# A change to a kernel

A Trainium2 kernel in raw Bass. Each change is traced through the code before it is run; then its result is given, and at the end why.

## The inputs

The reference program's inputs, by name, type and shape:

~~~text
x: float32 [8, 512, 512]
ctx_768: float32 [8, 77, 384]
L0_xattn_Wq: float32 [512, 512]
L0_xattn_Wk: float32 [384, 512]
L0_xattn_Wv: float32 [384, 512]
L0_xattn_Wo: float32 [512, 512]
L0_xattn_bo: float32 [512]
L0_ffn_clip_x: float32 [1]
L0_ffn_clip_down: float32 [1]
L0_ffn_w_gate: float32 [1408, 512]
L0_ffn_w_up: float32 [1408, 512]
L0_ffn_w_down: float32 [512, 1408]
~~~

## The kernel

This version passes the check below. Parts that the changes do not touch are left out, as marked.

~~~python
import concourse.bass as bass
from concourse import mybir
from contextlib import ExitStack
class Waits:
    def __init__(self, engine):
        self.engine, self.passed = engine, {}
    def wait_ge(self, sem, value):
        if value > self.passed.get(sem.name, 0):
            self.passed[sem.name] = value
            self.engine.wait_ge(sem, value)
def block_kernel(nc, x, xT, ctxT, Wq, Wk, Wv, Wo, bo, clip_x, clip_h, w_gate, w_up, w_down, out):
    f32, f32r, bf16 = mybir.dt.float32, mybir.dt.float32r, mybir.dt.bfloat16
    i8 = mybir.dt.int8
    ALU, ACT, AX = mybir.AluOpType, mybir.ActivationFunctionType, mybir.AxisListType
    NB, L, H, D, I = 8, 77, 8, 512, 1408
    NT, NI = 32, 11
    HL = H * L
    MAGIC = 12582912.0
    FLT_MAX = 3.4028234663852886e38
    EPS = 1e-5
    DEPTH = 6
    XR, UR, RR, SR = 9, 3, 4, 3
# ... lines 23 to 25 left out
    with ctx:
        def sb(stack, name, shape, dt=f32):
            return stack.enter_context(nc.sbuf_tensor(name, shape, dt))
        def dram(name, shape, dt):
            return nc.dram_tensor(name, shape, dt, kind="Internal").ap()
        def sem(name):
            return ctx.enter_context(nc.semaphore(name))
# ... lines 33 to 37 left out
        identF = sb(ctx, "identF", [128, 128])
        ones = sb(ctx, "ones", [128, 128])
        bob = sb(ctx, "bob", [128, D])
        sdb = sb(ctx, "sdb", [128, D])
# ... lines 42 to 75 left out
        setup = ExitStack()
        wkr = sb(setup, "wkr", [128, 3, D])
        ctr = sb(setup, "ctr", [128, 3, NB * L])
        wqr = sb(setup, "wqr", [128, 4, D])
        wks = sb(setup, "wks", [128, 2, 3, D], f32r)
        wor = sb(setup, "wor", [128, 4, D])
        wvr = sb(setup, "wvr", [128, 3, D])
# ... lines 83 to 88 left out
        P = sb(late, "P", [128, UR, HL])
        PN = sb(late, "PN", [128, 2, 640])
# ... lines 91 to 111 left out
        QO = ctx.enter_context(nc.psum_tensor("QO", [128, 1024], f32))
        SP = ctx.enter_context(nc.psum_tensor("SP", [128, 1024], f32))
        PTP = ctx.enter_context(nc.psum_tensor("PTP", [128, 1024], f32))
        WOP = ctx.enter_context(nc.psum_tensor("WOP", [128, 512], f32))
        MI = ctx.enter_context(nc.psum_tensor("MI", [128, 512], f32))
        ld_k = [sem(f"ld_k{k}") for k in range(3)]
        ld_k_rest = sem("ld_k_rest")
        ld_wq, ld_wv, ld_wo, ld_bo, ld_clip = [sem("ld_" + s) for s in ("wq", "wv", "wo", "bo", "clip")]
# ... lines 120 to 134 left out
        C_ONES, C_KST, C_MHALF, C_MAGIC, C_IDENT_F, C_VBD, C_PN = 1, 2, 3, 4, 6, 7, 8
        ct_hi, wk_hi, wq_hi, xT_hi, wv_hi, wo_hi = [sem(s) for s in ("ct_hi", "wk_hi", "wq_hi", "xT_hi", "wv_hi", "wo_hi")]
        ct_lo, wk_lo, wk_lo_pool, wv_lo, wo_lo = [sem(s) for s in ("ct_lo", "wk_lo", "wk_lo_pool", "wv_lo", "wo_lo")]
        wk_hi_dve, ct_first = sem("wk_hi_dve"), sem("ct_first")
        ws_sum, wq_sum, wq_c = sem("ws_sum"), sem("wq_sum"), sem("wq_c")
        wq_lo_pool, wq_lo_dve = sem("wq_lo_pool"), sem("wq_lo_dve")
# ... lines 141 to 155 left out
        G_COL, G_TOP, G_INV, G_DONE = 1, 2, 3, 4
# ... lines 157 to 162 left out
        def n2_f(b, tt):
            return n2b[:, b % 2, tt, :].rearrange("p (a c) -> p a c", a=2)
        def n2_i8(b, tt):
            return n2b[:, b % 2, tt, :].bitcast(i8).rearrange("p (a c) -> p a c", a=2)[:, :, 0:256]
        xT_banks = [WOP[:, :], MI[:, :], PTP[:, 512:1024], PTP[:, 0:512]]
        def xT_i8(k):
            return n2b[:, 0, k, :].bitcast(i8)[:, 0:512]
        top_bank = [SP[:, 512:640], MI[:, 0:128]]
        h0_i8 = sil[:, 2, :].bitcast(i8)[:, 0:512]
        def h_f(b, k0, k1):
            return h[:, b, k0:k1, :].rearrange("p k (a c) -> p (k a) c", a=2)
        def h_i8(b, k0, k1):
            return h[:, b, k0:k1, :].bitcast(i8).rearrange("p k (a c) -> p (k a) c", a=2)[:, :, 0:256]
# ... lines 176 to 190 left out
        k_banks = [QO[:, 0:512], QO[:, 512:1024], SP[:, 0:512], SP[:, 512:1024], PTP[:, 0:512], PTP[:, 512:1024],
                   MI[:, :], WOP[:, :]]
        down_bank = [QO[:, 0:512], QO[:, 512:1024], SP[:, 0:512], SP[:, 512:1024], PTP[:, 0:512], PTP[:, 512:1024],
                     WOP[:, :], MI[:, :]]
        def cols(t):
            return slice(t * 128, t * 128 + 128)
        def v_width(r):
            return min(128, NB * L - r * 128)
        def S_bank(n):
            return QO if n == 30 else SP
        def S4(n):
            return S_bank(n)[:, :].rearrange("p (a c) -> p a c", a=2)[:, :, 0:308].rearrange("p a (h l) -> p a h l", h=4)
        def P4(n):
            return P[:, n % UR, 0:HL].rearrange("p (a h l) -> p a h l", a=2, h=4)
        def P3(n):
            return P[:, n % UR, 0:HL].rearrange("p (h l) -> p h l", h=H)
        def PT_src(n):
            return (QO if n == 30 else PTP)[:, 0:640].rearrange("p (k c) -> p k c", k=5)
        def wo_bank(n):
            return {30: PTP[:, 0:512], 31: SP[:, 0:512]}.get(n, (WOP, MI)[n % 2][:, :])
        QO_USES = [("q", 0, m) for m in range(4)] + [("v", r) for r in range(4)]
        QO_USES += [("q", 1, m) for m in range(4)] + [("q", 2, 0)]
# ... lines 213 to 216 left out
        QO_AT = {use: k for k, use in enumerate(QO_USES)}
        def qo_bank(*use):
            k = QO_AT[use] % 2
            return QO[:, k * 512:k * 512 + 512]
        PV_ORDER = {b: (2, 3, 0, 1) if b < 7 else (0, 1, 2, 3) for b in range(NB)}
        def v_bank(r):
            return qo_bank("v", r) if r < 4 else MI[:, :]
        def v_place(r):
            return vst[:, r % 2] if r < 4 else x1[:, 2:4, :].bitcast(f32r)
        def pv_count(b, j):
            return 4 * b + PV_ORDER[b].index(j) + 1
        def pv_bank(b, j):
            return qo_bank("pv", b, j) if j < 2 else SP[:, (j - 2) * 512:(j - 2) * 512 + 512]
        LO_POOL = {0: (), 1: (1, 3), 2: (1, 3)}
        LO_DVE = {0: (0, 1, 2, 3), 1: (0, 2), 2: (0, 2)}
        for b_ in range(3, NB):
            LO_POOL[b_], LO_DVE[b_] = (0, 1, 2), (3,)
        def lo_pool_count(b):
            return sum(len(LO_POOL[i]) for i in range(b + 1))
        def lo_dve_count(b):
            return sum(len(LO_DVE[i]) for i in range(b + 1))
        BIAS_ORDER = [3, 0, 1, 2, *range(4, NT)]
        W_ORDER = [*range(22)]
        for at_, tile_ in ((4, 22), (8, 23), (12, 24), (16, 25)):
            W_ORDER.insert(at_, tile_)
        def w_row(i):
            r = W_ORDER[i]
            return (wg_v[r], 4) if r < 11 else (wu_v[r - 11], 4) if r < 22 else (wd_v[r - 22], NI)
        LATER = (0, 1, 2, 3, 4)
        GROUPS = [2, 3, 4, 5, 6, 7, 0, 1]
        H_AT = {b: b % DEPTH for b in range(2, 8)}
        H_AT[0], H_AT[1] = 2, 3
        LAST = [(7, slice(0, 320)), (3, slice(320, 512))]
        PARTS = {i: [(k, k + 1) for k in range(NI)] if i == 0 else [(0, 3), (3, 6), (6, 9), (9, 11)] for i in range(NB)}
        PART_MAJOR = 3
        def part(i, p):
            return p + 1 if i == 0 else NI + 4 * (i - 1) + p + 1
        def quant_at(b):
            return (0, 1, 3, 4) if b == 0 else (0, 2, 4, 6)
        def wait_qo_free(w, *use):
            before = QO_USES[QO_AT[use] - 2]
            if before[0] == "q":
                w.wait_ge(q_out, 4 * before[1] + before[2] + 1)
            elif before[0] == "v":
                w.wait_ge(v_lo, before[1] + 1)
            else:
                w.wait_ge(os_lo, pv_count(before[1], before[2]))
        def tensor_program(e):
            w = Waits(e)
            def three(ps, pairs):
                n = len(pairs)
                for i, (lh, ll, rh, rl) in enumerate(pairs):
                    e.matmul(ps, lh, rh, start=(i == 0), stop=False)
                    e.matmul(ps, lh, rl, start=False, stop=False)
                    mm = e.matmul(ps, ll, rh, start=False, stop=(i == n - 1))
                return mm
            def k_part(m, k, i):
                half, j = m // 4, m % 4
                return e.matmul(k_banks[m][:, 0:308], wks[:, int(i == 1), k, cols(j)],
                                cts[:, int(i == 2), k, half * 308:half * 308 + 308],
                                start=(k == 0 and i == 0), stop=(k == 2 and i == 1))
            def k_chunk(k):
                w.wait_ge(wk_hi_dve, 1)
                w.wait_ge(wk_hi, k)
                if k == 0:
                    w.wait_ge(ct_first, 1)
                    for m in range(4):
                        k_part(m, 0, 0)
                w.wait_ge(ct_hi, k + 1)
                for m in range(4 if k == 0 else 0, 7):
                    k_part(m, k, 0)
                w.wait_ge(ct_lo, k + 1)
                for m in range(7):
                    k_part(m, k, 2)
                if k < 2:
                    w.wait_ge(wk_lo, k + 1)
                else:
                    w.wait_ge(wk_lo_pool, 1)
                for m in range(7):
                    mm = k_part(m, k, 1)
                    if k == 2:
                        mm.then_inc(k_mm, 1)
            def k_last():
                w.wait_ge(wq_c, 4)
                for k in range(3):
                    for i in (0, 2, 1):
                        mm = k_part(7, k, i)
                mm.then_inc(k_mm, 1)
            def q_pairs(m):
                return [(wqs[:, 0, k, cols(m)], wqs[:, 1, k, cols(m)], xTs[:, 0, k, :], xTs[:, 1, k, :]) for k in range(4)]
            def q_first():
                pairs = [q_pairs(0), q_pairs(1)]
                banks = [qo_bank("q", 0, 0), qo_bank("q", 0, 1)]
                w.wait_ge(K_act, 2)
                def high(m, k):
                    w.wait_ge(wq_hi, k + 1)
                    w.wait_ge(xT_hi, k + 1)
                    return e.matmul(banks[m], pairs[m][k][0], pairs[m][k][2], start=(k == 0), stop=False)
                def weight_low(m, k):
                    if k < 3:
                        w.wait_ge(wq_lo_pool, k + 1)
                    else:
                        w.wait_ge(wq_lo_dve, 1)
                    return e.matmul(banks[m], pairs[m][k][1], pairs[m][k][2], start=False, stop=False)
                def input_low(m, k):
                    w.wait_ge(xT_lo_dve, k + 1)
                    return e.matmul(banks[m], pairs[m][k][0], pairs[m][k][3], start=False, stop=(k == 3))
                high(0, 0)
                weight_low(0, 0)
                input_low(0, 0)
                high(0, 1)
                w.wait_ge(K_act, 3)
                w.wait_ge(K_dve, 1)
                high(1, 0)
                weight_low(1, 0)
                input_low(1, 0)
                high(1, 1)
                for m in range(2):
                    weight_low(m, 1)
                for m in range(2):
                    high(m, 2)
                for m in range(2):
                    input_low(m, 1)
                for m in range(2):
                    high(m, 3)
# ... lines 342 to 349 left out
            def q_chunk(b, m):
                wait_qo_free(w, "q", b, m)
                w.wait_ge(xT_lo_pool, lo_pool_count(b))
                w.wait_ge(xT_lo_dve, lo_dve_count(b))
                bank, pairs = qo_bank("q", b, m), q_pairs(m)
                for k in range(4):
                    e.matmul(bank, pairs[k][0], pairs[k][2], start=(k == 0), stop=False)
                    e.matmul(bank, pairs[k][0], pairs[k][3], start=False, stop=False)
                    mm = e.matmul(bank, pairs[k][1], pairs[k][2], start=False, stop=(k == 3))
                    if m == 3 and k < 3:
                        mm.then_inc(xT_used, 1)
                mm.then_inc(q_mm, 1)
            def q_high(b, k0, k1):
                bank, pairs = qo_bank("q", b, 0), q_pairs(0)
                wait_qo_free(w, "q", b, 0)
                for k in range(k0, k1):
                    w.wait_ge(xT_hi, 4 * b + k + 1)
                    e.matmul(bank, pairs[k][0], pairs[k][2], start=(k == 0), stop=False)
                    e.matmul(bank, pairs[k][1], pairs[k][2], start=False, stop=False)
            def q_low(b):
                bank, pairs = qo_bank("q", b, 0), q_pairs(0)
                for k in range(4):
                    w.wait_ge(xT_lo_pool, lo_pool_count(b - 1) + sum(i <= k for i in LO_POOL[b]))
                    w.wait_ge(xT_lo_dve, lo_dve_count(b - 1) + sum(i <= k for i in LO_DVE[b]))
                    mm = e.matmul(bank, pairs[k][0], pairs[k][3], start=False, stop=(k == 3))
                mm.then_inc(q_mm, 1)
            def v_rows(r):
                n = v_width(r)
                ws = slice(r * 128, r * 128 + n)
                if r < 4:
                    wait_qo_free(w, "v", r)
                w.wait_ge(wv_lo, 3)
                three(v_bank(r)[0:n, :], [(cts[:, 0, k, ws], cts[:, 1, k, ws], wvs[:, 0, k, :], wvs[:, 1, k, :])
                                                for k in range(3)]).then_inc(v_mm, 1)
            def S_pairs(n, j0, j1):
                b, t = n // 4, n % 4
                for j in range(j0, j1):
                    at = (j // 2) * 512 + (j % 2) * 154
                    mm = e.matmul(S_bank(n)[:, at:at + 154], qs[:, b % 2, j, cols(t)], kst[:, b, j, :],
                                  start=(j % 2 == 0), stop=True, skip_group_check=True)
                return mm
            def S(n):
# ... lines 392 to 400 left out
                w.wait_ge(q_out, 4 * b + 4)
                if n == 30:
                    w.wait_ge(os_lo, pv_count(6, 0))
                    w.wait_ge(os_lo, pv_count(6, 1))
                else:
                    w.wait_ge(sm_sub, 60 if n == 31 else 2 * n)
                if t == 1 and b > 0:
                    w.wait_ge(os_lo, pv_count(b - 1, 2))
                    w.wait_ge(os_lo, pv_count(b - 1, 3))
                S_pairs(n, 0, 4).then_inc(S_mm, 1)
            def PT(n):
                w.wait_ge(sm_nrm, 2 * n + 2)
                if n == 30:
                    w.wait_ge(sm_sub, 62)
                else:
                    w.wait_ge(PT_lo, 30 if n == 31 else n)
                w.wait_ge(const, C_PN)
                for k in range(5):
                    mm = e.transpose(PT_src(n)[:, k, :], PN[:, n % 2, cols(k)], identF[:, :])
                mm.then_inc(PT_mm, 1)
            def PV_rest(b):
                w.wait_ge(PT_lo, 4 * b + 4)
                w.wait_ge(ld_vb, 192 * (b + 1))
                if b < 7:
                    wait_qo_free(w, "pv", b, 0)
                    wait_qo_free(w, "pv", b, 1)
                w.wait_ge(sm_sub, 2 * min(4 * b + 5, NT))
                for i, (hv, hp) in enumerate(((0, 0), (0, 1), (1, 0))):
                    for j in range(4):
                        q = slice(32 * j, 32 * j + 32)
                        e.matmul(pv_bank(b, j), vbd[q, hv, 4, :], pts[q, hp, 4, :], start=(i == 0), stop=False)
            def PV(b, j):
                bank = pv_bank(b, j)
                e.matmul(bank, vbd[:, 0, j, :], pts[:, 0, j, :], start=False, stop=False)
                e.matmul(bank, vbd[:, 0, j, :], pts[:, 1, j, :], start=False, stop=False)
                e.matmul(bank, vbd[:, 1, j, :], pts[:, 0, j, :], start=False, stop=True).then_inc(pv_mm, 1)
            def PV_all(b):
                PV_rest(b)
                for j in PV_ORDER[b]:
                    PV(b, j)
            def wo(n):
                b, t = n // 4, n % 4
                w.wait_ge(wo_lo, 4)
                if n == 1:
                    w.wait_ge(v_lo, 5)
                if n == 30:
                    w.wait_ge(PT_lo, 32)
                elif n == 31:
                    w.wait_ge(os_lo, pv_count(7, 2))
                else:
                    w.wait_ge(x1_, n - 1)
                for j in range(4):
                    w.wait_ge(os_lo, pv_count(b, j) if b == 7 else pv_count(b, 1))
                    e.matmul(wo_bank(n), os_[:, 0, j, cols(t)], wos[:, 0, j, :], start=(j == 0), stop=False)
                    e.matmul(wo_bank(n), os_[:, 0, j, cols(t)], wos[:, 1, j, :], start=False, stop=False)
                    mm = e.matmul(wo_bank(n), os_[:, 1, j, cols(t)], wos[:, 0, j, :], start=False, stop=(j == 3))
                mm.then_inc(wo_mm, 1)
            def keep_clock(n, bank):
                for _ in range(n):
                    e.matmul(bank[:, 0:128], ones[:, :], ones[:, :], start=True, stop=True)
            w.wait_ge(const, C_ONES)
            for _ in range(12):
                e.matmul(WOP[:, 0:128], ones[:, :], ones[:, :], start=True, stop=True)
            k_chunk(0)
            k_chunk(1)
            w.wait_ge(ws_sum, 3)
            e.matmul(WOP[:, :], ones[:, :], wsum[0], start=True, stop=True).then_inc(wq_sum, 1)
            k_chunk(2)
            k_last()
            q_first()
            for m in range(2, 4):
                q_chunk(0, m)
            S(0)
            v_rows(0)
            v_rows(1)
            S(1)
            v_rows(2)
            PT(0)
            v_rows(3)
            q_high(1, 0, 4)
            q_low(1)
            S(2)
            q_chunk(1, 1)
            PT(1)
            S(3)
            q_chunk(1, 2)
            q_chunk(1, 3)
            q_high(2, 0, 2)
            PT(2)
            S(4)
            q_high(2, 2, 4)
            q_low(2)
            PT(3)
            v_rows(4)
            for b in range(1, 7):
                s = 4 * b
                if b > 1:
                    wo(s - 5)
                PV_all(b - 1)
                PT(s)
                S(s + 1)
                q_chunk(b + 1, 1)
                S(s + 2)
                wo(s - 4)
                PT(s + 1)
                S(s + 3)
                q_chunk(b + 1, 2)
                q_chunk(b + 1, 3)
                wo(s - 3)
                PT(s + 2)
                S(s + 4)
                wo(s - 2)
                PT(s + 3)
                if b + 2 < NB:
                    q_high(b + 2, 0, 4)
                    q_low(b + 2)
            wo(23)
            PV_all(6)
            PT(28)
            S(29)
            S(30)
            wo(24)
            S(31)
            wo(25)
# ... lines 525 to 534 left out
            for r in range(4):
                mm = e.matmul(QO[:, 512 + r * 128:640 + r * 128], ones[:, :], wraw[:, 0, cols(r)], start=True, stop=True)
            mm.then_inc(sd_mm, 1)
            for k in range(4):
# ... lines 539 to 544 left out
            w.wait_ge(g_, G_COL)
            e.matmul(top_bank[0], gcol[:, 0:1].broadcast_to([128, 128]), identF[:, :], start=True, stop=True).then_inc(g_mm, 1)
            keep_clock(8, QO)
            def first_two():
# ... lines 549 to 556 left out
                for bank, c, done in four:
                    w.wait_ge(xq_T_dve, 2)
                    e.matmul(bank, wgu_v[:, 2, cols(c)], nT[:, 0, :, 2, :], start=False, stop=False)
                    w.wait_ge(xq_T_act, 2)
                    e.matmul(bank, wgu_v[:, 3, cols(c)], nT[:, 0, :, 3, :], start=False, stop=True).then_inc(done, 1)
            def ffn(b, ic):
                n = b * NI + ic
# ... lines 564 to 576 left out
            def ffn_last(half):
                n = NB * NI - 1
                at = (n % 2) * 512
                if half:
                    w.wait_ge(silu, n - 1)
                    w.wait_ge(h_, n - 1)
                gp = QO[:, at:at + 256] if half else PTP[:, 0:256]
                up = SP[:, at:at + 256] if half else PTP[:, 512:768]
                for ps, col, done in ((gp, NI - 1, gate_mm), (up, 2 * NI - 1, up_mm)):
                    for k in range(4):
                        mm = e.matmul(ps, wgu_v[:, k, cols(col)], nT[:, 1, 2 * half:2 * half + 2, k, :], start=(k == 0),
                                      stop=(k == 3))
                    mm.then_inc(done, 1)
            first_two()
            for b in range(NB):
                for ic in range(2 if b == 0 else 0, NI - 1 if b == NB - 1 else NI):
                    ffn(b, ic)
            ffn_last(0)
            ffn_last(1)
            keep_clock(6, WOP)
            w.wait_ge(g_, G_DONE + G_COL)
            e.matmul(top_bank[1], gcol[:, 1:2].broadcast_to([128, 128]), identF[:, :], start=True, stop=True).then_inc(g_mm, 1)
            keep_clock(5, WOP)
            def down_part(i, tt, p):
                m = 4 * i + tt
                k0, k1 = PARTS[i][p]
                w.wait_ge(h_q, 1 if (i, p) == (0, 0) and tt < 2 else part(i, p) + 1)
                w.wait_ge(ld_wd, 16)
                w.wait_ge(o_m, m - 7)
                w.wait_ge(g_, G_DONE + G_INV)
                for k in range(k0, k1):
                    mm = e.matmul(down_bank[m % 8], hq[:, i % 2, k, cols(tt)], wd[:, k, :], start=(k == 0), stop=(k == NI - 1))
                if k1 == NI:
                    mm.then_inc(dn_mm, 1)
            for i in range(PART_MAJOR):
                for p in range(len(PARTS[i])):
                    for tt in range(4):
                        down_part(i, tt, p)
            for i in range(PART_MAJOR, NB):
                for tt in range(3 if i == NB - 1 else 4):
                    for p in range(4):
                        down_part(i, tt, p)
            for bank, ws in LAST:
                ps = down_bank[bank]
                w.wait_ge(o_m, 24 if bank == 7 else 28)
                for k in range(NI):
                    mm = e.matmul(ps[:, ws], hq[:, 1, k, cols(3)], wd[:, k, ws], start=(k == 0), stop=(k == NI - 1))
                mm.then_inc(dn_mm, 1)
        def scalar_program(e):
            w = Waits(e)
            def copy(dst, src):
                return e.activation(dst, src, ACT.Copy)
            def split_k(k):
                if k == 0:
                    w.wait_ge(ld_k[0], 32)
                    copy(cts[:, 0, 0, 0:308], ctr[:, 0, 0:308]).then_inc(ct_first, 1)
                    w.wait_ge(ld_k_rest, 16)
                    copy(cts[:, 0, 0, 308:616], ctr[:, 0, 308:616]).then_inc(ct_hi, 1)
                    return
                w.wait_ge(ld_k[k], 32)
                copy(cts[:, 0, k, :], ctr[:, k, :]).then_inc(ct_hi, 1)
                copy(wks[:, 0, k, :], wkr[:, k, :]).then_inc(wk_hi, 1)
            def k_out(m, g):
                half, j = m // 4, m % 4
                w.wait_ge(k_mm, m + 1)
                w.wait_ge(const, C_KST)
                copy(kst[64 * g:64 * g + 64, 4 * half:4 * half + 4, j, L * g:L * g + L],
                     k_banks[m][64 * g:64 * g + 64, 0:308].rearrange("p (b l) -> p b l", b=4)).then_inc(K_act, 1)
            def q_copy(b, m):
                w.wait_ge(q_mm, 4 * b + m + 1)
                if b >= 2:
                    w.wait_ge(S_mm, 4 * (b - 2) + 4)
                w.wait_ge(ct_lo, 3)
                w.wait_ge(wq_lo_pool, 3)
                w.wait_ge(wq_lo_dve, 1)
                copy(qs[:, b % 2, m, :], qo_bank("q", b, m)).then_inc(q_out, 1)
            def split_hi(b, k):
                w.wait_ge(ld_xT, 16 * (b + 1))
                if k < 3:
                    w.wait_ge(xT_used, 3 * (b - 1) + k + 1)
                else:
                    w.wait_ge(q_mm, 4 * b)
                copy(xTs[:, 0, k, :], xTr[:, k, :]).then_inc(xT_hi, 1)
            def v_high(r):
                n = v_width(r)
                w.wait_ge(v_mm, r + 1)
                if r < 4:
                    w.wait_ge(st_v[r % 2], 16 * (r // 2))
                copy(v_place(r)[0:n, 0, :], v_bank(r)[0:n, :]).then_inc(v_hi, 1)
            def soft_exp(n):
                w.wait_ge(sm_sub, 2 * n + 2)
                w.wait_ge(r8_, 2 * n + 2)
                e.activation(P[:, n % UR, 0:HL], P[:, n % UR, 0:HL], ACT.Exp, scale=r8[:, n:n + 1]).then_inc(sm_exp, 1)
            def PT_high(n):
                b, t = n // 4, n % 4
                w.wait_ge(PT_mm, n + 1)
                w.wait_ge(pv_mm, 4 * b)
                w.wait_ge(wo_lo, 4)
                w.wait_ge(wv_lo, 3)
                copy(pts[:, 0, :, cols(t)], PT_src(n)).then_inc(PT_hi, 1)
            def PV_high(b):
                for j in PV_ORDER[b]:
                    w.wait_ge(pv_mm, pv_count(b, j))
                    w.wait_ge(wo_mm, 4 * b)
                    w.wait_ge(st_v[0], 32)
                    w.wait_ge(st_v[1], 32)
                    copy(os_[:, 0, j, :], pv_bank(b, j)).then_inc(os_hi, 1)
            def normed(n):
                k = n % RR
                w.wait_ge(mr2_, 3 * n + 2 if n == NT - 1 else 3 * n + 3)
                w.wait_ge(st_n2[k], 16 * (n // RR))
                w.wait_ge(amx_, n - RR + 1)
                e.activation(n2[:, k, :], x1[:, k, :], ACT.Identity, bias=mr2[:, n:n + 1],
                             scale=r2[:, n:n + 1]).then_inc(n2_act, 1)
            def w_round(i):
                v = wraw[:, i % 2, 0:w_row(i)[1] * 128]
                w.wait_ge(w_iv, 3 * i + 3)
                w.wait_ge(const, C_MAGIC)
                e.activation(v, v, ACT.Identity, bias=magic[:, :], scale=wiv[:, i:i + 1]).then_inc(w_y, 1)
            e.dma_start(wkr[:, 0, :], wk_v[0]).then_inc(ld_k[0], 16)
            e.dma_start(wkr[:, 1, :], wk_v[1]).then_inc(ld_k[1], 16)
            e.dma_start(wqr[:, 2:4, :], wq_v[:, 2:4, :]).then_inc(ld_wq, 16)
            e.dma_start(wkr[:, 2, :], wk_v[2]).then_inc(ld_k[2], 16)
            for k in range(3):
                split_k(k)
            for k in range(4):
# ... lines 703 to 706 left out
                w.wait_ge(wq_c, k + 1)
                copy(wqs[:, 0, k, :], wqr[:, k, :]).then_inc(wq_hi, 1)
                split_hi(0, k)
            for m in range(2, 8):
# ... lines 711 to 713 left out
            for k in range(3):
                w.wait_ge(ld_wv, 16)
                copy(wvs[:, 0, k, :], wvr[:, k, :]).then_inc(wv_hi, 1)
            q_copy(0, 2)
            w.wait_ge(ld_wo, 16)
            for k in range(4):
                copy(wos[:, 0, k, :], wor[:, k, :]).then_inc(wo_hi, 1)
            q_copy(0, 3)
            for k in range(4):
# ... lines 723 to 795 left out
            for j in PV_ORDER[7]:
                w.wait_ge(pv_mm, pv_count(7, j))
                w.wait_ge(wo_mm, 28)
                copy(os_[:, 0, j, :], pv_bank(7, j)).then_inc(os_hi, 1)
            normed(25)
            normed(26)
# ... lines 802 to 806 left out
            for n in range(27, NT - 1):
                normed(n)
            w.wait_ge(sg_e, 1)
            w.wait_ge(sg_, 3)
            e.activation(warm[:, :], sge[0:1, :], ACT.Silu)
            w.wait_ge(sd_mm, 1)
            copy(sdb[:, :], QO[:, 512:1024]).then_inc(sdb_, 1)
            normed(NT - 1)
            def inverse(which):
                w.wait_ge(g_, which * G_DONE + G_INV)
                w.wait_ge(sg_, 3)
                e.activation(g2[:, which, 1:2], rtop[:, which:which + 1], ACT.Identity,
                             scale=k127[:, which:which + 1]).then_inc(gi_, 1)
            def quant_y(b, tt):
                w.wait_ge(ld_n2b[b % 2][tt], 16 * (b // 2 + 1))
                w.wait_ge(gi_, 1)
                e.activation(n2_i8(b, tt), n2_f(b, tt), ACT.Identity, scale=g2[:, 0, 1:2]).then_inc(x_y, 1)
            def first_chunk(k):
                w.wait_ge(x_tr, 4)
                w.wait_ge(gi_, 1)
                e.activation(xT_i8(k), xT_banks[k], ACT.Identity, scale=g2[:, 0, 1:2]).then_inc(x_i_act, 1)
                w.wait_ge(x_i_act, k // 2 + 1)
                copy(nT[:, 0, :, k, :], xT_i8(k).rearrange("p (t c) -> p t c", t=4)).then_inc(xq_T_act, 1)
            def gate(b, ic):
                n = b * NI + ic
                w.wait_ge(gate_mm, n + 1)
                w.wait_ge(fsc_, 1)
                w.wait_ge(h_, n - SR + 1)
                e.activation(sil[:, n % SR, :], QO[:, (n % 2) * 512:(n % 2) * 512 + 512], ACT.Silu,
                             scale=fsc[:, ic:ic + 1]).then_inc(silu, 1)
            inverse(0)
            first_chunk(1)
            first_chunk(3)
            for b in range(NB):
                for ic in range(NI - 1 if b == NB - 1 else NI):
                    gate(b, ic)
                    if b + 1 < NB and ic in quant_at(b):
                        quant_y(b + 1, quant_at(b).index(ic))
            n = NB * NI - 1
            for half in range(2):
                at = (n % 2) * 512
                w.wait_ge(gate_mm, n + 1 + half)
                w.wait_ge(h_, n - SR + 1)
                e.activation(sil[:, n % SR, half * 256:half * 256 + 256], QO[:, at:at + 256] if half else PTP[:, 0:256],
                             ACT.Silu, scale=fsc[:, NI - 1:NI]).then_inc(silu, 1)
            inverse(1)
            for i in range(NB):
                for p, (k0, k1) in enumerate(PARTS[i]):
                    if (i, p) == (0, 0):
                        continue
                    b = GROUPS[i]
                    w.wait_ge(gi_, 2)
                    if b < 2:
                        w.wait_ge(ld_h[b][p], 16)
                    e.activation(h_i8(H_AT[b], k0, k1), h_f(H_AT[b], k0, k1), ACT.Identity,
                                 scale=g2[:, 1, 1:2]).then_inc(h_y, 1)
        def vector_program(e):
            w = Waits(e)
            def less(dst, a, b):
                return e.tensor_tensor(dst, a, b.bitcast(f32), ALU.subtract)
            def split_k(k):
                if k == 0:
                    w.wait_ge(ld_k[0], 32)
                    e.tensor_copy(wks[:, 0, 0, :], wkr[:, 0, :]).then_inc(wk_hi_dve, 1)
                w.wait_ge(ct_hi, k + 1)
                less(cts[:, 1, k, :], ctr[:, k, :], cts[:, 0, k, :]).then_inc(ct_lo, 1)
                if k < 2:
                    w.wait_ge(wk_hi_dve, 1)
                    w.wait_ge(wk_hi, k)
                    less(wks[:, 1, k, :], wkr[:, k, :], wks[:, 0, k, :]).then_inc(wk_lo, 1)
            def k_out(m):
                half, j = m // 4, m % 4
                w.wait_ge(k_mm, m + 1)
                w.wait_ge(const, C_KST)
                e.tensor_copy(kst[64:128, 4 * half:4 * half + 4, j, L:2 * L],
                              k_banks[m][64:128, 0:308].rearrange("p (b l) -> p b l", b=4)).then_inc(K_dve, 1)
            def split_lo(b, k):
                w.wait_ge(xT_hi, 4 * b + k + 1)
                less(xTs[:, 1, k, :], xTr[:, k, :], xTs[:, 0, k, :]).then_inc(xT_lo_dve, 1)
            def v_low(r):
                n = v_width(r)
                w.wait_ge(v_hi, r + 1)
                if r < 4:
                    w.wait_ge(st_v[r % 2], 16 * (r // 2))
                less(v_place(r)[0:n, 1, :], v_bank(r)[0:n, :], v_place(r)[0:n, 0, :]).then_inc(v_lo, 1)
            def soft_max(n):
                w.wait_ge(S_mm, n + 1)
                w.wait_ge(sm_sub, 2 * (n - 1))
                e.reduce_max(mx8[:, n % 2, :].rearrange("p (a h) -> p a h", a=2), S4(n), AX.X).then_inc(sm_sub, 1)
            def soft_sub(n):
                mb = mx8[:, n % 2, :].rearrange("p (a h) -> p a h", a=2).unsqueeze(3).broadcast_to([128, 2, 4, L])
                w.wait_ge(sm_sub, 2 * n + 1)
                w.wait_ge(sm_nrm, 2 * (n - UR + 1))
                w.wait_ge(wk_lo, 2)
                w.wait_ge(wk_lo_pool, 1)
                w.wait_ge(ct_lo, 3)
                e.tensor_tensor(P4(n), S4(n), mb, ALU.subtract).then_inc(sm_sub, 1)
            def soft_sum(n):
                w.wait_ge(sm_exp, n + 1)
                e.reduce_sum(sm8[:, n % 2, :], P3(n), AX.X).then_inc(sm_rec, 1)
            def soft_rec(n):
                w.wait_ge(sm_rec, 2 * n + 1)
                w.wait_ge(sm_nrm, 2 * (n - 1))
                e.reciprocal(rs8[:, n % 2, :], sm8[:, n % 2, :]).then_inc(sm_rec, 1)
            def PT_low(n):
                w.wait_ge(PT_hi, n + 1)
                less(pts[:, 1, :, cols(n % 4)], PT_src(n), pts[:, 0, :, cols(n % 4)]).then_inc(PT_lo, 1)
            def PV_low(b, *heads):
                for j in heads or PV_ORDER[b]:
                    w.wait_ge(os_hi, pv_count(b, j))
                    w.wait_ge(wo_mm, 4 * b)
                    w.wait_ge(wo_lo, 4)
                    less(os_[:, 1, j, :], pv_bank(b, j), os_[:, 0, j, :]).then_inc(os_lo, 1)
            def first_stats(n):
                w.wait_ge(ld_xn[n % XR], 16 * (n // XR + 1))
                e.bn_stats(out=bn1[:, n % 2, :], in_=xn[:, n % XR, :]).then_inc(ag1, 1)
            def first_aggr(n):
                w.wait_ge(ag1, 2 * n + 1)
                e.bn_aggr(out=mv1[:, n, :], in_=bn1[:, n % 2, :]).then_inc(ag1, 1)
            def residual(n):
                k = n % RR
                w.wait_ge(wo_mm, n + 1)
                w.wait_ge(xb, BIAS_ORDER.index(n) + 1)
                w.wait_ge(st_x1[k], 16 * (n // RR))
                w.wait_ge(n2_act, n - RR + 1)
                if n >= 2:
                    w.wait_ge(st_v[0], 48)
                e.tensor_tensor(x1[:, k, :], wo_bank(n), xn[:, n % XR, :], ALU.add).then_inc(x1_, 1)
            def residual_max(n):
                k = n % RR
                w.wait_ge(wo_mm, n + 1)
                w.wait_ge(xb, BIAS_ORDER.index(n) + 1)
                w.wait_ge(st_x1[k], 16 * (n // RR))
                w.wait_ge(n2_act, n - RR + 1)
                e.tensor_tensor_reduce(x1[:, k, :], wo_bank(n), xn[:, n % XR, :], 1.0, -FLT_MAX, ALU.add, ALU.max,
                                       ends[:, n - NT + 2, 0:1]).then_inc(x1_, 1)
            def row_min(n):
                w.wait_ge(x1_, n + 1)
                e.tensor_reduce(ends[:, n - NT + 2, 1:2], x1[:, n % RR, :], AX.X, ALU.min).then_inc(ends_, 1)
            def ends_normed(n):
                w.wait_ge(x1_, n + 1)
                w.wait_ge(ends_, n - NT + 3)
                w.wait_ge(ag2, 2 * n + 2)
                w.wait_ge(mr2_, 94)
                e.tensor_scalar(amx[:, 2 * n - NT + 2:2 * n - NT + 4], ends[:, n - NT + 2, :], mv2[:, n, 0:1], r2[:, n:n + 1],
                                ALU.subtract, ALU.mult).then_inc(amx_, 1)
            def second_stats(n):
                w.wait_ge(x1_, n + 1)
                e.bn_stats(out=bn2[:, n % 2, :], in_=x1[:, n % RR, :]).then_inc(ag2, 1)
            def second_aggr(n):
                w.wait_ge(ag2, 2 * n + 1)
                e.bn_aggr(out=mv2[:, n, :], in_=bn2[:, n % 2, :]).then_inc(ag2, 1)
            def largest(n):
                w.wait_ge(n2_act, n + 1)
                e.tensor_reduce(amx[:, n:n + 1], n2[:, n % RR, :], AX.X, ALU.max,
                                apply_absolute_value=True).then_inc(amx_, 1)
            def w_top(i):
                w.wait_ge(ld_w[i % 2], 16 * (i // 2 + 1))
                e.tensor_reduce(wmx[:, i:i + 1], wraw[:, i % 2, 0:w_row(i)[1] * 128], AX.X, ALU.max,
                                apply_absolute_value=True).then_inc(w_iv, 1)
            def w_scale(i):
                at = W_ORDER[i]
                w.wait_ge(w_iv, 3 * i + 1)
                e.tensor_scalar_mul(wsc[:, at:at + 1], wmx[:, i:i + 1], 1.0 / 127.0).then_inc(w_iv, 1)
            def w_inverse(i):
                at = W_ORDER[i]
                w.wait_ge(w_iv, 3 * i + 2)
                e.reciprocal(wiv[:, i:i + 1], wsc[:, at:at + 1]).then_inc(w_iv, 1)
# ... lines 975 to 982 left out
            for k in range(4):
                w.wait_ge(wq_sum, 1)
                e.scalar_tensor_tensor(out=wqr[:, k, :], in0=WOP[:, :], scalar=-1.0 / D, in1=wqr[:, k, :],
                                       op0=ALU.mult, op1=ALU.add).then_inc(wq_c, 1)
            k_out(1)
# ... lines 988 to 1184 left out
            def whole_scale(which, src):
                e.tensor_reduce(gcol[:, which:which + 1], src, AX.X, ALU.max, apply_absolute_value=True).then_inc(g_, 1)
                w.wait_ge(g_mm, which + 1)
                e.reduce_max(gtop[:, which:which + 1], top_bank[which], AX.X).then_inc(g_, 1)
                w.wait_ge(g_, which * G_DONE + G_TOP)
                w.wait_ge(sg_, 3)
                e.reciprocal(rtop[:, which:which + 1], gtop[:, which:which + 1]).then_inc(g_, 1)
            def scale_itself(which):
                w.wait_ge(g_, which * G_DONE + G_TOP)
                w.wait_ge(sg_, 2)
                e.tensor_scalar(g2[:, which, 0:1], gtop[:, which:which + 1], sg[:, which:which + 1], 1.0 / 127.0,
                                ALU.mult, ALU.mult).then_inc(g_, 1)
# ... lines 1197 to 1199 left out
            def first_chunk(k):
                w.wait_ge(x_tr, 4)
                w.wait_ge(g_, G_INV)
                e.tensor_scalar(xT_i8(k), xT_banks[k], rtop[:, 0:1], k127[:, 0:1], ALU.mult, ALU.mult).then_inc(x_i_dve, 1)
                w.wait_ge(x_i_dve, k // 2 + 1)
                e.tensor_copy(nT[:, 0, :, k, :], xT_i8(k).rearrange("p (t c) -> p t c", t=4)).then_inc(xq_T_dve, 1)
            def quant_x(b, tt):
                w.wait_ge(x_y, 4 * (b - 1) + tt + 1)
                if b > 1:
                    w.wait_ge(x_turn, 16 * (b - 1))
                e.tensor_copy(qb[:, tt, :].rearrange("p (a c) -> p a c", a=2), n2_i8(b, tt)).then_inc(x_q, 1)
# ... lines 1211 to 1223 left out
            def h_largest(n, hv):
                w.wait_ge(h_, n + 1)
                e.tensor_reduce(hmx[:, n:n + 1], hv, AX.X, ALU.max, apply_absolute_value=True).then_inc(hmx_, 1)
            first_chunk(0)
            first_chunk(2)
# ... lines 1229 to 1253 left out
            def quant_h(i, p):
                k0, k1 = PARTS[i][p]
                w.wait_ge(h_y, part(i, p) - 1)
                if i >= 2:
                    w.wait_ge(dn_mm, 4 * (i - 1))
                e.tensor_copy(hq[:, i % 2, k0:k1, :].rearrange("p k (a c) -> p (k a) c", a=2),
                              h_i8(H_AT[GROUPS[i]], k0, k1)).then_inc(h_q, 1)
            def down_out(i, tt):
                m = 4 * i + tt
                w.wait_ge(dn_mm, m + 1)
                w.wait_ge(sds, 1)
                w.wait_ge(st_o[m % 8], 16 * (m // 8))
                w.wait_ge(x_q, NT - 4)
                e.tensor_tensor(xo[:, m % 8, :], down_bank[m % 8], sdb[:, :], ALU.mult).then_inc(o_m, 1)
                if m == 30:
                    w.wait_ge(o_m, 31)
                    w.wait_ge(ld_x1b[0], 16)
                    e.tensor_tensor(xo[:, m % 8, :], xo[:, m % 8, :], sil[:, 0, :], ALU.add).then_inc(o_a, 1)
            def down_last(i):
                bank, ws = LAST[i]
                w.wait_ge(dn_mm, 32 + i)
                w.wait_ge(st_o[7], 48)
                e.tensor_tensor(xo[:, 7, ws], down_bank[bank][:, ws], sdb[:, ws], ALU.mult).then_inc(o_m, 1)
                w.wait_ge(o_m, 32 + i)
                w.wait_ge(ld_x1b[1], 16)
                e.tensor_tensor(xo[:, 7, ws], xo[:, 7, ws], sil[:, 1, ws], ALU.add).then_inc(o_a, 1)
# ... lines 1280 to 1304 left out
                    if tt == 2:
                        quant_h(i + 1, 3)
                    down_out(i, tt)
            for i in range(PART_MAJOR, NB):
                for tt in range(3 if i == NB - 1 else 4):
                    if i < NB - 1:
                        quant_h(i + 1, tt)
                    down_out(i, tt)
            for i in range(2):
                down_last(i)
        def gpsimd_program(e):
            w = Waits(e)
            def less(dst, a, b):
                return e.tensor_tensor(dst, a, b.bitcast(f32), ALU.subtract)
            def split_lo(b, *chunks):
                for k in chunks or LO_POOL[b]:
                    w.wait_ge(xT_hi, 4 * b + k + 1)
                    less(xTs[:, 1, k, :], xTr[:, k, :], xTs[:, 0, k, :]).then_inc(xT_lo_pool, 1)
            def first_scale(n):
                w.wait_ge(ag1, 2 * n + 2)
                e.tensor_scalar(va[:, n:n + 1], mv1[:, n, 1:2], EPS, 64.0, ALU.add, ALU.mult).then_inc(r8_, 1)
                w.wait_ge(r8_, 2 * n + 1)
                w.wait_ge(const, C_MHALF)
                e.tensor_tensor(r8[:, n:n + 1], va[:, n:n + 1], mhalf[:, :], ALU.pow).then_inc(r8_, 1)
            def first_bias(n):
                w.wait_ge(ag1, 2 * n + 1)
                w.wait_ge(ld_bo, 16)
                e.tensor_tensor(xn[:, n % XR, :], xn[:, n % XR, :], bob[:, :], ALU.add).then_inc(xb, 1)
            def soft_norm(n):
                w.wait_ge(sm_rec, 2 * n + 2)
                w.wait_ge(PT_mm, n - 1)
                w.wait_ge(const, C_PN)
                for at, l0, l1, pitch in ((0, 0, M0, 64), (512, M0, L, 16)):
                    to = PN[:, n % 2, at:at + H * pitch].rearrange("p (h l) -> p h l", h=H)[:, :, 0:l1 - l0]
                    rb = rs8[:, n % 2, :].unsqueeze(2).broadcast_to([128, H, l1 - l0])
                    e.tensor_tensor(to, P3(n)[:, :, l0:l1], rb, ALU.mult).then_inc(sm_nrm, 1)
            def second_scale(n):
                w.wait_ge(ag2, 2 * n + 2)
                at = 3 * n
                if n == NT - 1:
                    w.wait_ge(va31_, 1)
                else:
                    e.tensor_scalar(vb[:, n:n + 1], mv2[:, n, 1:2], EPS, 1.0, ALU.add, ALU.mult).then_inc(mr2_, 1)
                    at += 1
                    w.wait_ge(mr2_, at)
                e.tensor_tensor(r2[:, n:n + 1], vb[:, n:n + 1], mhalf[:, :], ALU.pow).then_inc(mr2_, 1)
                w.wait_ge(mr2_, at + 1)
                e.tensor_scalar(mr2[:, n:n + 1], mv2[:, n, 0:1], r2[:, n:n + 1], -1.0, ALU.mult, ALU.mult).then_inc(mr2_, 1)
            def w_integer(i):
                n = w_row(i)[1] * 128
                w.wait_ge(w_y, i + 1)
                w.wait_ge(st_w[i % 2], 16 * (i // 2))
                e.tensor_scalar(wint[:, i % 2, 0:n], wraw[:, i % 2, 0:n], -MAGIC, 1.0, ALU.add, ALU.mult).then_inc(w_int, 1)
            e.memset(ones[:, :], 1.0).then_inc(const, 1)
            e.memset(kst[:, :, :, :], 0.0).then_inc(const, 1)
            e.memset(mhalf[:, :], -0.5).then_inc(const, 1)
            e.memset(magic[:, :], MAGIC).then_inc(const, 1)
            e.memset(identF[:, :], 0.0).then_inc(const, 1)
            w.wait_ge(const, C_IDENT_F - 1)
            e.affine_select(out=identF[:, :], in_=identF[:, :], compare_op=ALU.not_equal, fill=1.0, base=0,
                            pattern=[[-1, 128]], channel_multiplier=1).then_inc(const, 1)
            w.wait_ge(wk_hi, 2)
            less(wks[:, 1, 2, :], wkr[:, 2, :], wks[:, 0, 2, :]).then_inc(wk_lo_pool, 1)
            for k in range(3):
                w.wait_ge(wq_hi, k + 1)
                less(wqs[:, 1, k, :], wqr[:, k, :], wqs[:, 0, k, :]).then_inc(wq_lo_pool, 1)
            first_scale(0)
            for k in range(4):
                w.wait_ge(wo_hi, k + 1)
                less(wos[:, 1, k, :], wor[:, k, :], wos[:, 0, k, :]).then_inc(wo_lo, 1)
            w.wait_ge(wo_lo, 4)
            w.wait_ge(wv_lo, 3)
            e.memset(vbd[:, :, :, :].bitcast(f32), 0.0).then_inc(const, 1)
            w.wait_ge(ct_lo, 3)
            w.wait_ge(wk_lo, 2)
            w.wait_ge(wk_lo_pool, 1)
            e.memset(PN[:, :, 512:640], 0.0).then_inc(const, 1)
            soft_norm(0)
            first_scale(1)
            first_scale(2)
            split_lo(1, 1)
            split_lo(1, 3)
            first_scale(3)
            soft_norm(1)
            first_bias(3)
            for n in range(3):
                first_bias(n)
            soft_norm(2)
            w_integer(0)
            first_scale(4)
            first_bias(4)
            soft_norm(3)
            split_lo(2)
            w_integer(1)
            soft_norm(4)
            w_integer(2)
            for n in (5, 6):
                first_scale(n)
            for n in (5, 6):
                first_bias(n)
            for b in range(1, 7):
                s = 4 * b
                if b > 1:
                    second_scale(s - 5)
                soft_norm(s + 1)
                first_scale(s + 3)
                w_integer(s - 1)
                first_bias(s + 3)
                for t in (1, 2, 3):
                    n = s + t
                    soft_norm(n + 1)
                    if t == 2 and b + 2 < NB:
                        split_lo(b + 2)
                    if n - 1 < 26:
                        w_integer(n - 1)
                    second_scale(n - 5)
                    first_scale(n + 3)
                    first_bias(n + 3)
            first_scale(31)
            second_scale(23)
            soft_norm(29)
            soft_norm(30)
            soft_norm(31)
# ... lines 1428 to 1440 left out
        def sync_program(e):
            w = Waits(e)
            def load_xT(b):
                if b:
                    w.wait_ge(xT_lo_pool, lo_pool_count(b - 1))
                    w.wait_ge(xT_lo_dve, lo_dve_count(b - 1))
                e.dma_start(xTr[:, :, :], xT_v[:, :, b * 512:(b + 1) * 512]).then_inc(ld_xT, 16)
            def load_xn(n):
                w.wait_ge(x1_, n - XR + 1)
                e.dma_start(xn[:, n % XR, :], x_v[n]).then_inc(ld_xn[n % XR], 16)
            def store_v(r):
                n = v_width(r)
                w.wait_ge(v_hi, r + 1)
                w.wait_ge(v_lo, r + 1)
                e.dma_start(vd[r * 128:r * 128 + n], v_place(r)[0:n].bitcast(f32)).then_inc(st_v[r % 2], 16)
# ... lines 1456 to 1470 left out
            def store_x1(n):
                w.wait_ge(x1_, n + 1)
                e.dma_start(out_v[n], x1[:, n % RR, :]).then_inc(st_x1[n % RR], 16)
            def store_n2(n):
                w.wait_ge(n2_act, n + 1)
                e.dma_start(n2d[n], n2[:, n % RR, :]).then_inc(st_n2[n % RR], 16)
            def load_w(i):
                src, n = w_row(i)
                w.wait_ge(w_int, i - 1)
                w.wait_ge(wo_lo, 4)
                w.wait_ge(wv_lo, 3)
                e.dma_start(wraw[:, i % 2, 0:n * 128], src).then_inc(ld_w[i % 2], 16)
            def store_w(i):
                r, n = W_ORDER[i], w_row(i)[1]
                w.wait_ge(w_int, i + 1)
                to = wgud[r * 128:r * 128 + 128, :] if r < 22 else wdd[(r - 22) * 128:(r - 21) * 128, :]
                e.dma_start(to, wint[:, i % 2, 0:n * 128]).then_inc(st_w[i % 2], 16)
            def load_wgu(k):
                w.wait_ge(q_mm, 32)
                w.wait_ge(st_w[0], 208)
                w.wait_ge(st_w[1], 208)
                e.dma_start_transpose(wgu_v[:, k, :], wgud[:, k * 128:k * 128 + 128]).then_inc(ld_wgu, 16)
            def load_n2(b):
# ... lines 1494 to 1503 left out
                for tt in range(4):
                    e.dma_start(n2b[:, b % 2, tt, :], n2d[4 * b + tt]).then_inc(ld_n2b[b % 2][tt], 16)
            e.dma_start(ctr[:, 0, 0:308], ctx_v[0][:, 0:308]).then_inc(ld_k[0], 16)
            e.dma_start(ctr[:, 0, 308:616], ctx_v[0][:, 308:616]).then_inc(ld_k_rest, 16)
            e.dma_start(ctr[:, 1, :], ctx_v[1]).then_inc(ld_k[1], 16)
            e.dma_start(wqr[:, 0:2, :], wq_v[:, 0:2, :]).then_inc(ld_wq, 16)
            e.dma_start(ctr[:, 2, :], ctx_v[2]).then_inc(ld_k[2], 16)
            load_xT(0)
            e.dma_start(wvr[:, :, :], Wv.rearrange("(k p) n -> p k n", p=128)).then_inc(ld_wv, 16)
# ... lines 1513 to 1619 left out
        def _(e):
            sync_program(e)
        @block.gpsimd
        def _(e):
            gpsimd_program(e)
        @block.scalar
        def _(e):
            scalar_program(e)
        @block.vector
        def _(e):
            vector_program(e)
        @block.tensor
        def _(e):
            tensor_program(e)
def kernel(**inputs):
# ... lines 1635 to 1649 left out
    args = [nc.dram_tensor(k, a.shape, mb.dt.from_np(a.dtype), kind="ExternalInput").ap()
            for k, a in arrays.items()]
    args.append(nc.dram_tensor("out_0", (4096, 512), mb.dt.float32, kind="ExternalOutput").ap())
# ... lines 1653 to 1656 left out
~~~

## The check

Each version is built for the chip and then run in the instruction-level simulator with its race detector on. The run must end, and the outputs must be finite and agree with the reference within bounds. A version can fail by a data race, a semaphore race, a deadlock, NaN or inf, wrong values, a read of memory that it has not written, or a refusal by the build. The simulator fills memory that was never written with NaN and refuses most reads of bytes that still belong to an earlier tile.

## Change 1, to the kernel above

~~~diff
--- before.py
+++ after.py
@@ -276,8 +276,10 @@
                                 cts[:, int(i == 2), k, half * 308:half * 308 + 308],
                                 start=(k == 0 and i == 0), stop=(k == 2 and i == 1))
             def k_chunk(k):
-                w.wait_ge(wk_hi_dve, 1)
-                w.wait_ge(wk_hi, k)
+                if k < 2:
+                    w.wait_ge(wk_hi_dve, k + 1)
+                else:
+                    w.wait_ge(wk_hi, 1)
                 if k == 0:
                     w.wait_ge(ct_first, 1)
                     for m in range(4):
@@ -459,7 +461,7 @@
                 for _ in range(n):
                     e.matmul(bank[:, 0:128], ones[:, :], ones[:, :], start=True, stop=True)
             w.wait_ge(const, C_ONES)
-            for _ in range(12):
+            for _ in range(10):
                 e.matmul(WOP[:, 0:128], ones[:, :], ones[:, :], start=True, stop=True)
             k_chunk(0)
             k_chunk(1)
@@ -635,7 +637,8 @@
                     return
                 w.wait_ge(ld_k[k], 32)
                 copy(cts[:, 0, k, :], ctr[:, k, :]).then_inc(ct_hi, 1)
-                copy(wks[:, 0, k, :], wkr[:, k, :]).then_inc(wk_hi, 1)
+                if k == 2:
+                    copy(wks[:, 0, 2, :], wkr[:, 2, :]).then_inc(wk_hi, 1)
             def k_out(m, g):
                 half, j = m // 4, m % 4
                 w.wait_ge(k_mm, m + 1)
@@ -865,14 +868,13 @@
             def less(dst, a, b):
                 return e.tensor_tensor(dst, a, b.bitcast(f32), ALU.subtract)
             def split_k(k):
-                if k == 0:
-                    w.wait_ge(ld_k[0], 32)
-                    e.tensor_copy(wks[:, 0, 0, :], wkr[:, 0, :]).then_inc(wk_hi_dve, 1)
+                if k < 2:
+                    w.wait_ge(ld_k[k], 32)
+                    e.tensor_copy(wks[:, 0, k, :], wkr[:, k, :]).then_inc(wk_hi_dve, 1)
                 w.wait_ge(ct_hi, k + 1)
                 less(cts[:, 1, k, :], ctr[:, k, :], cts[:, 0, k, :]).then_inc(ct_lo, 1)
                 if k < 2:
-                    w.wait_ge(wk_hi_dve, 1)
-                    w.wait_ge(wk_hi, k)
+                    w.wait_ge(wk_hi_dve, k + 1)
                     less(wks[:, 1, k, :], wkr[:, k, :], wks[:, 0, k, :]).then_inc(wk_lo, 1)
             def k_out(m):
                 half, j = m // 4, m % 4
@@ -1363,7 +1365,7 @@
             w.wait_ge(const, C_IDENT_F - 1)
             e.affine_select(out=identF[:, :], in_=identF[:, :], compare_op=ALU.not_equal, fill=1.0, base=0,
                             pattern=[[-1, 128]], channel_multiplier=1).then_inc(const, 1)
-            w.wait_ge(wk_hi, 2)
+            w.wait_ge(wk_hi, 1)
             less(wks[:, 1, 2, :], wkr[:, 2, :], wks[:, 0, 2, :]).then_inc(wk_lo_pool, 1)
             for k in range(3):
                 w.wait_ge(wq_hi, k + 1)
~~~

### Trace

1. The hunks, in order.
 - (a) `k_chunk`: the waits on `wk_hi_dve` and `wk_hi` become `wk_hi_dve >= k + 1` for k = 0, 1 and `wk_hi >= 1` for k = 2.
 - (b) The warm-up loop runs 10 matmuls into `WOP[:, 0:128]`, where it ran 12.
 - (c) Scalar `split_k`: the copy of `wkr[:, 1, :]` into `wks[:, 0, 1, :]` goes, and only the chunk 2 copy increments `wk_hi`.
 - (d) Vector `split_k`: the high copy is made for k = 0 and k = 1, with a wait on `ld_k[k]` and an increment of `wk_hi_dve`. The low part waits `wk_hi_dve >= k + 1`.
 - (e) GpSimd: the wait before the chunk 2 low part goes from `wk_hi >= 2` to `wk_hi >= 1`.

2. The new totals come first. Scalar runs `for k in range(3): split_k(k)`. At k = 0 it returns after `ct_first` and one `ct_hi`. At k = 1 it waits `ld_k[1] >= 32`, copies `cts[:, 0, 1, :]` and raises `ct_hi` to 2, with no weight copy. At k = 2 it raises `ct_hi` to 3, then `copy(wks[:, 0, 2, :], wkr[:, 2, :]).then_inc(wk_hi, 1)`. So `wk_hi` ends at 1 and its only increment means chunk 2. On Vector, `wk_hi_dve` becomes 1 after chunk 0 and 2 after chunk 1.

3. Hunk (a), traced through the `Waits` cache, which drops a wait whose value is not above the one already passed.
 - k = 0: `wait_ge(wk_hi_dve, 1)` is emitted. The matmuls read `wks[:, 0, 0, ...]`, written by the increment just waited for.
 - k = 1: value 2 exceeds 1, so a second wait is emitted. The matmuls read `wks[:, 0, 1, ...]`, whose only printed writer is now the second Vector copy.
 - k = 2: `wk_hi` is absent from `passed`, so `wait_ge(wk_hi, 1)` is emitted. It covers `wks[:, 0, 2, ...]`.
 `k_last` reads all three chunks again with m = 7, later on the same engine, behind these same waits. The high weights are covered in every trip.

4. Do the other operands of `k_chunk` still have their own orders, now that `wk_hi` no longer says anything about chunk 1? The context high part is behind `w.wait_ge(ct_hi, k + 1)`, the context low part behind `ct_lo >= k + 1`. The low weights are behind `wk_lo >= 1`, then 2, then `wk_lo_pool >= 1`. Nothing here took its order from the removed `wk_hi` step.

5. Hunk (d), the new Vector instruction. `e.tensor_copy(wks[:, 0, 1, :], wkr[:, 1, :])` has a float32 input and a float32r output in SBUF, 128 partitions from 0, 512 elements. The chunk 0 copy has the same form. Who writes `wkr[:, 1, :]`? Scalar issues `e.dma_start(wkr[:, 1, :], wk_v[1]).then_inc(ld_k[1], 16)`, and Sync issues `ctr[:, 1, :]` with another 16 on `ld_k[1]`. The Trainium skill's DMA page says that only a full count tells that data has landed, and that two DMAs sharing a semaphore can fill each other's partial counts. The wait is for 32, the whole sum of both, so no mixture of partial counts can meet it early. Chunk 0 has the same structure: `ctr[:, 0, 0:308]` and `wkr[:, 0, :]` add 16 each to `ld_k[0]`.

6. Is the read of the freshly copied bytes on Vector protected? `less(wks[:, 1, 1, :], wkr[:, 1, :], wks[:, 0, 1, :])` reads what the copy wrote a little earlier on the same engine. The Trainium skill's VectorE page warns that the drain between operations does not make such a read safe without a semaphore. Here `w.wait_ge(wk_hi_dve, k + 1)` gives 2 for k = 1, and Vector's cache holds 1 from k = 0, so the wait is emitted and is met only by the chunk 1 copy. In between stands `less(cts[:, 1, 1, :], ...)`, which touches only `cts` and `ctr`. For k = 2 neither branch runs, leaving `ct_hi >= 3` and the context low part. All inputs of these subtractions start at partition 0, so no quadrant mismatch arises.

7. Hunk (e). GpSimd waits `wk_hi >= 1`, then reads `wkr[:, 2, :]` and `wks[:, 0, 2, :]`. Could value 1 be met by a chunk 1 copy? That increment no longer exists; step 2 leaves only chunk 2. Scalar waits `ld_k[2] >= 32` before that copy, so the raw `wkr[:, 2, :]` is loaded too.

8. Could a wait on a removed increment remain, which would hang? Among printed lines `wk_hi` is waited for in `k_chunk` and in GpSimd only, both at 1. `wk_hi_dve` is waited for at 1 and 2, and both values are reached. The calls of Vector's `split_k` lie in left-out lines 975 to 982, and other left-out stretches cannot be searched for these names.

9. Does the move close a cycle? Vector's new prerequisite is `ld_k[1]`, fed by a DMA that Scalar issues before any of its waits and by one that Sync issues in its opening lines. Then `ct_hi >= 2` needs Scalar, whose `split_k(0)` and `split_k(1)` wait only for `ld_k` and `ld_k_rest`. Tensor's `k_chunk(1)` waits for Vector, and neither new Vector step waits for Tensor. The chain runs one way.

10. Reuse of the `setup` space by the later buffers. `P` and `PN` are allocated from the `late` stack, so a new reader of `wkr[:, 1, :]` must finish before `P` is written. `soft_sub` waits `wk_lo >= 2`, `wk_lo_pool >= 1` and `ct_lo >= 3`; the `PN` memset waits for the same three. The new Vector copy precedes `wk_lo = 2` through the `wk_hi_dve >= 2` wait. Scalar's copy of `wkr[:, 2, :]` precedes `wk_lo_pool = 1` through `wk_hi >= 1`. The removed Scalar copy needs no cover any more. Writers over `wks` must follow Tensor's reads, and those have not moved.

11. Hunk (b). The warm-up matmuls write `WOP[:, 0:128]` with `start=True, stop=True`, and no printed instruction reads those results. `WOP` is next written by the `wsum` matmul with `start=True`, waited for through `wq_sum`, then by `k_last` with `start=(k == 0 and i == 0)`. Both follow on Tensor's own queue, and the PSUM page of the Trainium skill has a start matmul overwrite its output. Ten trips or twelve change only time.

12. Values. The high part of chunk 1 is rounded to float32r by Vector, and the low part is the raw value minus that rounded one, so the pair still sums to the original. The product takes high × high, high × low and low × high as before.

13. Weighing. No fault turned up on the printed lines. The riskiest new access is the read of `wks[:, 0, 1, :]` by `less` and by `k_chunk(1)`, closed by `wait_ge(wk_hi_dve, 2)` on each engine. What remains is a left-out wait on `wk_hi >= 2`, which would hang; no printed line suggests one. The forecast is a pass.

Verdict before the run: it passes the check (chance of passing: 94 in 100).

### Result

The version passed the check.

## Why change 1 passed

A near version was refused by the build:

~~~text
AssertionError: matmul output free dimension mismatch: expected 128 (rhs free dimension), but got 108
  line 1655, in kernel: block_kernel(nc, *args)
  line 1633, in block_kernel: @block.tensor
  line 1635, in _: tensor_program(e)
  line 465, in tensor_program: e.matmul(WOP[:, 0:108], ones[:, :], ones[:, :], start=True, stop=True)
~~~

From that version to this one:

~~~diff
--- before.py
+++ after.py
@@ -463,5 +463,5 @@
             w.wait_ge(const, C_ONES)
             for _ in range(10):
-                e.matmul(WOP[:, 0:108], ones[:, :], ones[:, :], start=True, stop=True)
+                e.matmul(WOP[:, 0:128], ones[:, :], ones[:, :], start=True, stop=True)
             k_chunk(0)
             k_chunk(1)
~~~

The change moves the float32r copy of weight chunk 1 from Scalar to Vector and renumbers the semaphores that announce it. The easiest break was a reader of `wks[:, 0, 1, :]` running ahead of that copy. In `k_chunk`, `w.wait_ge(wk_hi_dve, k + 1)` demands 2 at k = 1, a value that only the second Vector copy brings. In `split_k` the same wait stands before `less(wks[:, 1, k, :], ...)`; as step 6 notes, the drain alone does not make a same-engine read after a write safe. `wk_hi` now rises once, for chunk 2, so the waits in `k_chunk` and on GpSimd ask for 1. A wait left at 2 there would never be met (not run).

The near version differs only in the warm-up output, `WOP[:, 0:108]` against `WOP[:, 0:128]`. Its `rhs`, `ones[:, :]`, is 128 wide, so the builder stopped with "expected 128 (rhs free dimension), but got 108". Outside the DoubleRow mode, the rule, stated by the message, is that a matmul's output free dimension equals that of `rhs`. The passing line keeps 128 columns and changes only the trip count.

On a chip. No chip run of this version is shown, and a pass in the simulator leaves that open.

The trace in hindsight. The forecast was right. Steps 3 and 6 decided it: both waits for 2 on `wk_hi_dve` are emitted and met only by the chunk 1 copy. Step 10 says that the removed Scalar copy needs no cover; that holds, since it no longer runs, and the Vector copy that replaces it precedes `wk_lo` 2. No step that the forecast rests on is found false. Step 4 is too broad at k = 0, where the context high matmuls for m = 0 to 3 stand behind `ct_first` rather than `ct_hi`; the change does not touch that wait. Steps 8 and 13 left open a wait in unprinted lines on `wk_hi` at 2; the run ended, so none blocked it. Step 8 also relied on unprinted calls of Vector's `split_k`. Step 11 treated the trip count without checking the operand widths, which the near version shows to matter: `WOP[:, 0:128]` and `ones[:, :]` are both 128 wide.

To carry over. When a copy moves to another engine, recount both semaphores and check every wait on them, the new engine's own read of the copy included. When a warm-up matmul is edited, check that its output is as wide as `rhs`.
